# A change to a kernel

A Trainium2 kernel in raw Bass. Each change is traced through the code before it is run; then its result is given, and at the end why.

## The inputs

From the reference program:

~~~python
kernel_name = 'mk_seq_preln_d2_jaxref_r8_2044e9'
~~~

The reference program's inputs, by name, type and shape:

~~~text
L0_attn_hidden_states: float32 [8, 256, 128]
L0_attn_W_qkv: float32 [2048, 128]
L0_attn_conv_w: float32 [2048, 1, 4]
L0_attn_W_z: float32 [1024, 128]
L0_attn_W_b: float32 [16, 128]
L0_attn_W_a: float32 [16, 128]
L0_attn_dt_bias: float32 [16]
L0_attn_A_log: float32 [16]
L0_attn_norm_weight: float32 [64]
L0_attn_W_out: float32 [128, 1024]
L0_ffn_gate_w: float32 [8, 128]
L0_ffn_gate_b: float32 [8]
L0_ffn_w1: float32 [8, 128, 176]
L0_ffn_b1: float32 [8, 176]
L0_ffn_w3: float32 [8, 128, 176]
L0_ffn_b3: float32 [8, 176]
L0_ffn_w2: float32 [8, 176, 128]
L0_ffn_b2: float32 [8, 128]
L0_ffn_sw1: float32 [128, 176]
L0_ffn_sb1: float32 [176]
L0_ffn_sw3: float32 [128, 176]
L0_ffn_sb3: float32 [176]
L0_ffn_sw2: float32 [176, 128]
L0_ffn_sb2: float32 [128]
L1_attn_ln1_g: float32 [128]
L1_attn_ln1_b: float32 [128]
L1_attn_ln2_g: float32 [128]
L1_attn_ln2_b: float32 [128]
L1_attn_Wqkv: float32 [128, 384]
L1_attn_Wo: float32 [128, 128]
L1_attn_W1: float32 [128, 512]
L1_attn_b1: float32 [512]
L1_attn_W2: float32 [512, 128]
L1_attn_b2: float32 [128]
L1_ffn_shared_up: float32 [1, 128, 512]
L1_ffn_shared_down: float32 [1, 512, 128]
L1_ffn_routed_up: float32 [8, 128, 512]
L1_ffn_routed_down: float32 [8, 512, 128]
L1_ffn_router_w: float32 [128, 8]
~~~

## The kernel

This version passes the check below. Parts that the changes do not touch are left out, as marked.

~~~python
from contextlib import ExitStack
import numpy as np
import concourse.bass as bass
from concourse import mybir
F32 = mybir.dt.float32
BF16 = mybir.dt.bfloat16
ALU = mybir.AluOpType
ACT = mybir.ActivationFunctionType
X_AXIS = mybir.AxisListType.X
XY_AXIS = mybir.AxisListType.XY
P = 128
SEQS, SEQ = 8, 256
CH = SEQ // P
PAIRS, G = SEQS // 2, 2 * CH
KH, VH, DH = 8, 16, 64
# ... lines 16 to 19 left out
BATCH = 4
NB = VH // BATCH
# ... lines 22 to 38 left out
ATANH = [1.0 / k for k in (15, 13, 11, 9, 7, 5, 3)]
# ... lines 40 to 88 left out
class Steps:
    def __init__(self, engine, sem, seq, per_seq):
        self.engine, self.sem, self.seq, self.per_seq, self.n = engine, sem, seq, per_seq, 0
    def did(self, instruction):
        self.n += 1
        instruction.then_inc(self.sem, 1)
    def settle(self, but=0):
        if self.n > but:
            self.engine.wait_ge(self.sem, self.seq * self.per_seq + self.n - but)
def program(nc, t, out):
    with ExitStack() as ctx:
# ... lines 100 to 113 left out
        exp_a = sb("exp_a", [P, 2, VH])
# ... lines 115 to 137 left out
        def carve(phase, shape, at=None):
# ... lines 139 to 148 left out
        at = carve(1, [HEADS, P])
# ... lines 150 to 177 left out
        exp_out = sb("exp_out", [P, CH, 2 * VH])
        pre = sb("pre", [P, CH, 2 * VH])
        sp_s = sb("sp_s", [P, CH, 2 * VH])
        sp_z = sb("sp_z", [P, CH, 2 * VH])
        sp_p = sb("sp_p", [P, CH, 2 * VH])
        log_decay = [sb(f"log_decay{r}", [P, CH, VH]) for r in range(2)]
        log_beta = [sb(f"log_beta{r}", [P, CH, VH]) for r in range(2)]
# ... lines 185 to 193 left out
        kstate = w_eps
        qstate = carve(1, [VH, DH])
        gm = [inv[:, 16 * r:16 * (r + 1), :].rearrange("p i j -> p (i j)") for r in range(2)]
        gm += [xs32[:, 16 * r:16 * (r + 1), :].rearrange("p b d -> p (b d)") for r in range(2)]
        ssq = sb("ssq", [P, VH])
        o_rstd = sb("o_rstd", [P, VH])
        hzT = w_eps[:, :, :].rearrange("p (m a) d -> p m (a d)", a=2)
        logit = sb("logit", [P, G, E])
        rmax = sb("rmax", [P, G])
        rexp = sb("rexp", [P, G, E])
        rsum = sb("rsum", [P, G])
        score = sb("score", [P, G, E])
        biased = sb("biased", [P, G, E])
        top = sb("top", [P, G, 8])
        over2 = sb("over2", [P, G, E])
        is2 = sb("is2", [P, G, E])
        rank = sb("rank", [P, G, E])
        room = sb("room", [P, G])
        rw = sb("rw", [P, G, E + 1])
        gates = sb("gates", [P, G, E])
        rwT = sb("rwT", [P, G * P])
        hid0 = carve(2, [UP0, G * P])
        gate3 = [carve(2, [G * P]) for _ in range(3)]
        prod = [carve(2, [2, G * P])]
        pair_in = carve(2, [G, P])
        prod.append(carve(2, [2, G * P]))
        qk_tok = carve(2, [G * 2, AH, AP], at=AT_PAIR).rearrange("p (c q) h d -> p c q h d", q=2)
        qT = carve(2, [AG, G * P], at=AT_PAIR + G * 2 * AH * AP)
        kT = carve(2, [AG, G * P], at=AT_PAIR + G * 2 * AH * AP + AG * G * P)
        probsT = [carve(2, [4, 512]) for _ in range(2)]
        oT = [[carve(2, [512]) for _ in range(2)] for _ in range(2)]
        rot = carve(2, [2, AH, AD])
        rot2 = carve(2, [2, AH, AD])
        a_out = carve(2, [G, AH, AD])
        a_outT = carve(2, [G * P])
        x2 = carve(2, [G, P])
        h0 = carve(2, [G, P])
        xp = carve(2, [G, P])
        hid1 = [carve(2, [HT1, G * P]) for _ in range(2)]
        act_pad = sb("act_pad", [P, 1])
        pool_pad = sb("pool_pad", [P, 3])
        hT0 = sb("hT0", [P, G * P])[:, :]
        hT = carve(2, [G * P])
        hT_m = carve(2, [G * P])
        x_m = carve(2, [G, P])
        v_aug = carve(2, [G, AH, AV])
        a_den = sb("a_den", [P, G, AH])
        ps = ctx.enter_context(nc.psum_tensor("ps", [P, 8, 512], F32))
# ... lines 242 to 248 stand in the diff
            "ktok_psum ktok_ready vtok_psum vtok_ready gm_ready sum_psum dm_ready kk_psum at_ready pt_ready "
            "w1_in atc_ready atl_ready t2_ready tt_ready uc_ready um_blocks a32_psum x32_ready b32_psum u32_ready tt32_ready a64_psum x64_ready "
            "b64_psum u64_ready e_psum e_ready we_ready s_psum s_ready o_psum hz_ready hz_sq o_var o_rstd_ready "
            "merged hn_ready ks_psum r_ready qs_psum qs_done hzT_psum hzT_ready y_psum "
            "pair_loaded ln_var ln_rstd norm_scaled h_ready hT_psum hT_ready "
            "lg_psum shift_ready rexp_done rw_ready rwT_psum rwT_ready "
            "up_psum gate_done prod_ready hid_ready down_psum "
            "v_pad qkv_psum rot_ready vaug_ready qkT_psum qT_ready s_scores a_shifted max_ready "
            "q2_psum q2_ready st_psum probs_ready av_psum oT_ready oturn_psum aout_ready aoT_psum aoT_ready wo_psum xp_ready h_pool "
            "fup_psum fgelu fdown_psum mup_psum mgelu mdown_psum mlp_added mdown_used x_stored "
        ).split()
        s = {n: sem(n) for n in names}
        block = ctx.enter_context(nc.Block())
        def after(engine, name, count):
            if count > 0:
                engine.wait_ge(s[name], count)
        def stages(it):
            return 0 <= it < SEQS, 0 <= it + 1 < SEQS, 0 <= it + 2 < SEQS
        def squared(i):
            return dm[i % 2][:, 0:VH // 2, :].rearrange("p h (a d) -> p (h a) d", d=DH)
        def hz_slot(i, c):
            return hz[:, (CH * i + c) % 3, :, :]
        def up_bank(p, k):
            return 2 * (k % 3) if p > 0 else 3 * (k % 2)
        def prod_of(p, k):
            return (k // 2) % 2 if p > 0 else 0
        def over_heads(ap, n):
            return ap.unsqueeze(1).to_broadcast([ap.shape[0], n, ap.shape[1]])
        def over_last(ap, n):
            return ap.unsqueeze(2).to_broadcast([ap.shape[0], ap.shape[1], n])
        def over_last3(ap, n):
            return ap.unsqueeze(3).to_broadcast([ap.shape[0], ap.shape[1], ap.shape[2], n])
        def batch_of(ap, b):
            return ap.rearrange("p (g x a) -> p g x a", g=2, a=2)[:, :, b, :]
        def batch_rows(ap, c, b):
            return ap[:, VH * c:VH * (c + 1), :].rearrange("p (g x a) n -> p g x a n", g=2, a=2)[:, :, b, :, :]
        def tokens(dram, seq):
            return dram[bass.ds(seq, 1), :, :].rearrange("a (c p) d -> p (a c) d", p=P)
        def pair(dram, i):
            return dram[bass.ds(2 * i, 2), :, :].rearrange("a (c p) d -> p (a c) d", p=P)
        def conv_tile(f, m):
            return mix_qk[f % 2][:, m, :] if m < 2 * QK_TILES else mix_v[:, m - 2 * QK_TILES, :]
        @block.sync
        def _(sp):
            sp.dma_start(x_ln[:, :, :], tokens(t["x"], 0)).then_inc(s["ln_loaded"], 16)
            sp.dma_start(con[:, :], t["consts"]).then_inc(s["consts_in"], 16)
            sp.dma_start(w_ba[:, :], t["w_ba"]).then_inc(s["w_ba_in"], 16)
            sp.dma_start(w_mix, t["w_mix"]).then_inc(s["w_mix_in"], 16)
# ... lines 297 to 317 left out
                    sp.wait_ge(s["b64_psum"], 4 * SEQS)
                    sp.wait_ge(s["um_blocks"], QUADS * SEQS)
                    sp.dma_start(a_wqkv, t["a_wqkv"]).then_inc(s["w_c_in"], 16)
                    sp.dma_start(a_wo, t["a_wo"]).then_inc(s["w_c_in"], 16)
                    sp.dma_start(a_w1, t["a_w1"]).then_inc(s["w_c_in"], 16)
                    sp.dma_start(a_w2, t["a_w2"]).then_inc(s["w_c_in"], 16)
                    sp.dma_start(m_up[:, 0, :], t["shared_up"][0, :, :]).then_inc(s["w_d_in"], 16)
                    sp.dma_start(m_up[:, 1:E + 1, :], t["routed_up"]).then_inc(s["w_d_in"], 16)
                    sp.dma_start(m_down[:, 0, :, :], t["shared_down"]).then_inc(s["m_down_in"], 16)
                    sp.dma_start(m_down[:, 1:E + 1, :, :], t["routed_down"]).then_inc(s["m_down_in"], 16)
            sp.wait_ge(s["x1_stored"], 16 * SEQS)
            for it in range(PAIRS):
                if it + 1 < PAIRS:
                    sp.wait_ge(s["merged"], G * it + G)
                    sp.dma_start(pair_in[:, :, :], pair(out, it + 1)).then_inc(s["pair_loaded"], 16)
                if it > 0:
                    sp.wait_ge(s["mdown_used"], EXPERTS * it)
                    sp.dma_start(pair(out, it - 1), x_m[:, :, :]).then_inc(s["x_stored"], 16)
            sp.wait_ge(s["mdown_used"], EXPERTS * PAIRS)
            sp.dma_start(pair(out, PAIRS - 1), x_m[:, :, :]).then_inc(s["x_stored"], 16)
            sp.wait_ge(s["x_stored"], 16 * PAIRS)
        @block.gpsimd
        def _(pool):
            pool.memset(half_power[:, :], -0.5)
            pool.memset(act_pad[:, :], 0.0).then_inc(s["act_step"], 1)
            pool.memset(rw[:, :, E:E + 1], 1.0)
            pool.memset(pool_pad[:, 0:1], 0.0).then_inc(s["setup_pool"], 1)
            def cleared_tiles():
                pool.memset(um[:, :, :], 0.0).then_inc(s["tiles_cleared"], 1)
                pool.memset(tt[:, :, :], 0.0).then_inc(s["tiles_cleared"], 1)
            def scaled_w_out():
                pool.wait_ge(s["w_out_in"], 16)
                pool.wait_ge(s["small_in"], 16 * 6)
                pool.tensor_scalar(w_out[:, :, :], w_out[:, :, :], norm_w[:, 0:1], None, ALU.mult)\
                    .then_inc(s["norm_scaled"], 1)
            def weights_of_experts():
                for dst, name in ((w3[:, :], "w3"), (b1[:, :], "b1"), (b3[:, :], "b3"),
                                  (w2[:, :, :], "w2"), (gate_w[:, :], "gate_w")):
                    pool.dma_start(dst, t[name]).then_inc(s["w_b_in"], 16)
                pool.dma_start(gate_b[:, :], t["gate_b"].partition_broadcast(P)).then_inc(s["w_b_in"], 16)
                pool.memset(rwT[:, :], 0.0)
                pool.memset(w2r[:, :, :], 0.0)
                pool.memset(b2[:, :], 0.0).then_inc(s["w2r_cleared"], 1)
                pool.wait_ge(s["w2r_cleared"], 1)
                pool.dma_start(w2r[0:H1R, 0:E:2, :], t["w2r"][0:H1R, 0:E // 2, :]).then_inc(s["w_b_in"], 16)
                pool.dma_start(w2r[DH:DH + H1R, 1:E:2, :], t["w2r"][DH:DH + H1R, 0:E // 2, :]).then_inc(s["w_b_in"], 16)
                pool.dma_start(w2r[0:H1R, E, :], t["w2r"][0:H1R, E // 2, :]).then_inc(s["w_b_in"], 16)
                pool.dma_start(b2[0:E + 1, :], t["b2"]).then_inc(s["w_b_in"], 16)
            def inverse_root_of_norm(f):
# ... lines 367 to 372 stand in the diff
                    pool.wait_ge(s["logdec_ready"], n + 1)
                    after(pool, "uc_ready", n)
                if k == 2:
                    after(pool, "b32_psum", 2 * n)
                if k >= NB:
                    pool.wait_ge(s["sum_psum"], CH * NB * n + k - NB + 1)
                pool.tensor_tensor(gm[k % NB].rearrange("p (g a n) -> p g a n", g=2, a=2),
                                   upto.unsqueeze(1).unsqueeze(1).to_broadcast([P, 2, 2, P]),
                                   over_last3(batch_of(log_decay[n % 2][:, c, :], b), P), ALU.mult)\
                    .then_inc(s["gm_ready"], 1)
            def weighted(i, b):
                pool.wait_ge(s["e_ready"], 4 * i + b // 2 + 1)
                hs = slice(BATCH * b, BATCH * (b + 1))
                pool.tensor_tensor(w_eps[:, hs, :], eps[:, hs, :], over_last(ends[i % 2][:, 1, hs], DH), ALU.mult)\
                    .then_inc(s["we_ready"], 1)
            def root_of_squares(i, c):
                pool.wait_ge(s["o_var"], CH * i + c + 1)
                after(pool, "hn_ready", CH * i + c)
                pool.tensor_tensor(o_rstd[:, :], ssq[:, :], half_power[:, 0:VH], ALU.pow).then_inc(s["o_rstd_ready"], 1)
            def normalise(i, c):
                pool.wait_ge(s["o_rstd_ready"], CH * i + c + 1)
                pool.tensor_tensor(hz_slot(i, c), hz_slot(i, c), over_last(o_rstd[:, :], DH), ALU.mult)\
                    .then_inc(s["hn_ready"], 1)
            def unit_blocks(n, q):
                pool.wait_ge(s["uc_ready"], n + 1)
                after(pool, "e_psum", 4 * n)
                r = slice(BLOCK * q, BLOCK * (q + 1))
                pool.tensor_scalar(um[r, :, r], uc[r, :, :], -1.0, None, ALU.mult).then_inc(s["um_blocks"], 1)
            def inverse_root(i, k):
                lo, hi = NORMS[k]
# ... lines 403 to 408 stand in the diff
                if has_f:
                    inverse_root_of_norm(f)
                if it == -2:
                    pool.wait_ge(s["consts_in"], 16)
# ... lines 413 to 418 stand in the diff
                        weighted(i, b)
                if has_i:
                    root_of_squares(i, 0)
                    normalise(i, 0)
                if has_i:
                    root_of_squares(i, 1)
# ... lines 425 to 430 stand in the diff
                    unit_blocks(n, 3)
                    pool.wait_ge(s["um_blocks"], QUADS * n + 2)
                if it == SEQS - 2:
                    inverse_root(0, 0)
                    pool.wait_ge(s["ln_rstd"], 1)
                if has_f:
                    masked_decays(f, 0)
                    masked_decays(f, 1)
                    pool.wait_ge(s["gm_ready"], CH * NB * f + 2)
                if has_n:
                    unit_blocks(n, 0)
                    pool.wait_ge(s["um_blocks"], QUADS * n + 3)
                    unit_blocks(n, 1)
                    pool.wait_ge(s["um_blocks"], QUADS * n + 4)
                if has_f:
                    for k in range(2, NB + 1):
                        masked_decays(f, k)
                if it == -2:
                    cleared_tiles()
                    scaled_w_out()
                    weights_of_experts()
            me = Steps(pool, s["pool_step2"], 0, 0)
            def pair_layers(it, more):
                for k in range(1, 6):
                    inverse_root(it, k)
                pool.wait_ge(s["xp_ready"], it + 1)
                me.did(pool.tensor_tensor(x2[:, :, :], x2[:, :, :], xp[:, :, :], ALU.add))
                me.settle()
                pool.tensor_tensor(x2[:, :, :], x2[:, :, :], over_heads(a_b2[:, :], G), ALU.add)\
                    .then_inc(s["h_pool"], 1)
                inverse_root(it, 6)
                pool.wait_ge(s["h_ready"], it * N_LN + 7)
                pool.tensor_tensor(x2[:, :, :], x2[:, :, :], h_tok[:, :, :], ALU.add).then_inc(s["h_pool"], 1)
                if more:
                    inverse_root(it + 1, 0)
            pool.memset(v_aug[:, :, :, AD:AV], 0.0).then_inc(s["v_pad"], 1)
            pool.wait_ge(s["v_pad"], 1)
            pool.memset(v_aug[:, :, :, AD:AD + 1], 1.0)
            for it in range(PAIRS):
                pair_layers(it, it + 1 < PAIRS)
        @block.scalar
        def _(act):
            act.dma_start(conv_w[:, :, :], t["conv_w"]).then_inc(s["small_in"], 16)
            act.dma_start(dt_bias[:, :], t["dt_bias"].partition_broadcast(P)).then_inc(s["small_in"], 16)
            act.dma_start(a_log[:, :], t["A_log"].partition_broadcast(P)).then_inc(s["small_in"], 16)
            for j in range(2):
                act.dma_start(norm_w[DH * j:DH * (j + 1), :], t["norm_weight"].rearrange("(d a) -> d a", a=1))\
                    .then_inc(s["small_in"], 16)
# ... lines 479 to 484 left out
            act.wait_ge(s["act_step"], 1)
            act.activation(act_pad[:, :], act_pad[:, :], ACT.Exp, scale=0.0).then_inc(s["act_step"], 1)
            def exponentials_of_a():
                act.wait_ge(s["alog_split"], 2)
                act.activation(exp_a[:, :, :], exp_a[:, :, :], ACT.Exp).then_inc(s["setup_act"], 1)
# ... lines 490 to 493 left out
            def exponentials(f):
                act.wait_ge(s["exp_in_ready"], f + 1)
                after(act, "logdec_ready", f)
                act.activation(exp_out[:, :, :], exp_in[:, :, :], ACT.Exp).then_inc(s["exp_done"], 1)
            def decay_matrix(n, k):
                c, b = k // NB, k % NB
# ... lines 500 to 502 left out
                act.wait_ge(s["sum_psum"], CH * NB * n + k + 1)
                for h in range(BATCH):
                    v = (VH // 2) * (h // 2) + 2 * b + h % 2
                    ins = act.activation(dm[n % 2][:, VH * c + v, :], ps[:, k % 2, h * P:(h + 1) * P], ACT.Exp,
                                         bias=log_beta[n % 2][:, c, v:v + 1])
                ins.then_inc(s["dm_ready"], 1)
            def chunk_ends(n):
                act.wait_ge(s["gam_psum"], n + 1)
                after(act, "qs_done", 2 * (n - 1))
                after(act, "we_ready", NB * (n - 1))
# ... lines 513 to 541 left out
            def diagonal_blocks(n, c):
# ... lines 543 to 545 left out
                hi = NB if c == 0 else NB - 1
                act.wait_ge(s["at_ready"], CH * NB * n + NB * c + hi)
# ... lines 548 to 552 left out
            def solved32(n, c):
                act.wait_ge(s["a32_psum"], 2 * n + c + 1)
                after(act, "b32_psum", 2 * n)
                act.wait_ge(s["sum_psum"], CH * NB * (n + 1))
# ... lines 557 to 582 left out
            def solutions(i, c):
                if c == 0:
                    after(act, "o_psum", 4 * i)
                else:
                    act.wait_ge(s["o_psum"], 4 * i + 2)
                    act.wait_ge(s["we_ready"], NB * (i + 1))
# ... lines 589 to 758 left out
            def pair_layers(it, more):
# ... lines 760 to 767 left out
                def load_table(function):
                    act.wait_ge(s["act_step"], tables[0])
                    act.activation(act_pad[:, :], act_pad[:, :], function, scale=0.0).then_inc(s["act_step"], 1)
# ... lines 771 to 839 left out
        def _(pe):
# ... lines 841 to 862 left out
            def chunk_ends(n, f, has_f):
                if has_f:
                    pe.wait_ge(s["exp_in_ready"], f + 1)
                pe.wait_ge(s["logdec_ready"], n + 1)
                after(pe, "conv_done", NP * (n + 1))
                pe.matmul(ps[:, 2, 0:VH], upto, log_decay[n % 2][:, 1, :], start=True, stop=True)
                pe.matmul(ps[:, 2, VH:2 * VH], beyond, log_decay[n % 2][:, 0, :], start=True, stop=False)
                pe.matmul(ps[:, 2, VH:2 * VH], ident, log_beta[n % 2][:, 0, :], start=False, stop=True)\
                    .then_inc(s["gam_psum"], 1)
# ... lines 872 to 880 left out
            def project(f, p, n, has_n):
# ... lines 882 to 886 left out
                elif p < 2:
                    pe.wait_ge(s["dm_ready"], CH * NB * n + p + 7)
                elif p == 2:
                    pe.wait_ge(s["pt_ready"], CH * NB * (n + 1))
# ... lines 891 to 897 left out
            def decay_sums(n, k):
                if k < 2:
                    pe.wait_ge(s["conv_done"], NP * n + (0, 5)[k] + 1)
                else:
                    pe.wait_ge(s["dm_ready"], CH * NB * n + k - 1)
                if n == 0 and k == 0:
                    pe.wait_ge(s["setup_dve"], 2)
                pe.matmul(ps[:, k % 2, :].rearrange("p (h n) -> p h n", h=BATCH), causal_bf[:, 0, :],
                          over_heads(ident_bf[:, :], BATCH), start=True, stop=False, skip_group_check=True)
                pe.wait_ge(s["gm_ready"], CH * NB * n + k + 1)
                pe.matmul(ps[:, k % 2, :], beyond, gm[k % NB], start=False, stop=True, skip_group_check=True)\
                    .then_inc(s["sum_psum"], 1)
            def key_products(n, k):
                c, b = k // NB, k % NB
# ... lines 912 to 917 left out
                else:
                    pe.wait_ge(s["pt_ready"], CH * NB * n + k - 1)
# ... lines 920 to 925 left out
            def v_tokens(n, f, c, j, has_f):
# ... lines 927 to 932 left out
                elif c == 0:
                    pe.wait_ge(s["pt_ready"], CH * NB * (n + 1))
# ... lines 935 to 1004 left out
            def solve(i, c, g):
                if c == 0 and g == 0:
# ... lines 1007 to 1009 left out
                    if i + 1 < SEQS:
                        pe.wait_ge(s["pt_ready"], CH * NB * (i + 2))
# ... lines 1012 to 1031 left out
            def end_state(i):
                pe.wait_ge(s["ktok_ready"], i + 1)
                pe.wait_ge(s["we_ready"], NB * (i + 1))
# ... lines 1035 to 1081 left out
            def turn_first(i):
                pe.wait_ge(s["h_ready"], i * N_LN + 1)
                if i == 0:
                    pe.wait_ge(s["dm_ready"], CH * NB * SEQS)
# ... lines 1086 to 1109 left out
            for it in range(-2, SEQS):
# ... lines 1111 to 1209 left out
                if it == SEQS - 2:
# ... lines 1211 to 1213 left out
                    pe.wait_ge(s["pt_ready"], CH * NB * SEQS)
# ... lines 1215 to 1246 left out
            def pair_layers(it, more):
# ... lines 1248 to 1365 left out
                def turned_scores(u):
# ... lines 1367 to 1377 left out
                    for j in range(4):
# ... lines 1379 to 1381 left out
                        pe.matmul(out_j[:, :, 0:P], causal_bf[:, 0, :], over_heads(ident_bf[:, :], n),
# ... lines 1383 to 1486 left out
        def _(dve):
            dve.wait_ge(s["setup_pool"], 1)
            def constants_of_masks():
                dve.wait_ge(s["consts_in"], 16)
                dve.tensor_copy(ident_bf[:, :], ident).then_inc(s["setup_dve"], 1)
                dve.tensor_copy(causal_bf[:, :, :], over_heads(con[:, C_CAUSAL:C_CAUSAL + P], AG)).then_inc(s["setup_dve"], 1)
            def split_a_log():
                dve.wait_ge(s["small_in"], 16 * 6)
                dve.tensor_scalar(exp_a[:, 0, :], a_log[:, :], A_MOST, None, ALU.min).then_inc(s["alog_split"], 1)
                dve.tensor_scalar(exp_a[:, 1, :], a_log[:, :], A_MOST + 70.0, A_MOST, ALU.min, ALU.subtract)\
                    .then_inc(s["a_shifted"], 1)
                dve.wait_ge(s["a_shifted"], 1)
                dve.tensor_scalar(exp_a[:, 1, :], exp_a[:, 1, :], 0.0, None, ALU.max).then_inc(s["alog_split"], 1)
            def norm_before(me, src, chunks, prefix):
                lo, hi = chunks
                for c in range(lo, hi):
                    me.did(dve.bn_stats(stats[:, c, :], src[:, c, :]))
                me.settle()
                dve.memset(pad[:, :], 0.0)
                for c in range(lo, hi):
                    me.did(dve.bn_aggr(mv[:, c, :], stats[:, c, :]))
                me.settle()
                dve.tensor_scalar(var_eps[:, lo:hi], mv[:, lo:hi, 1], 1e-5, None, ALU.add).then_inc(s[prefix + "ln_var"], 1)
            def norm_after(me, src, dst, chunks, prefix, count):
                dve.wait_ge(s[prefix + "ln_rstd"], count)
                for c in range(*chunks):
                    ins = dve.tensor_scalar(dst[:, c, :], src[:, c, :], mv[:, c, 0:1], rstd[:, c:c + 1],
                                            ALU.subtract, ALU.mult)
                    if c < chunks[1] - 1:
                        me.did(ins)
                ins.then_inc(s[prefix + "h_ready"], 1)
            def prepare(me, f, part):
                if part == 0:
                    dve.wait_ge(s["ln_loaded"], 16 * f + 16)
                    norm_before(me, x_ln, (0, CH), "d_")
                else:
                    after(dve, "d_hT_psum", f)
                    norm_after(me, x_ln, h_tok, (0, CH), "d_", f + 1)
            def convolve(me, f, p):
                dve.wait_ge(s["seeded"], f * MIX + 2 * p + 2)
                for sh in range(1, TAPS):
                    if sh > 1:
                        me.settle()
                    for j in range(2):
                        m = 2 * p + j
                        ins = dve.scalar_tensor_tensor(
                            conv_tile(f, m)[:, sh:SEQ], ps[:, PAIR_BANK[p], j * SEQ:(j + 1) * SEQ - sh],
                            conv_w[:, m, TAPS - 1 - sh:TAPS - sh], conv_tile(f, m)[:, sh:SEQ], ALU.mult, ALU.add)
                        if sh < TAPS - 1:
                            me.did(ins)
                ins.then_inc(s["conv_done"], 1)
# ... lines 1538 to 1587 stand in the diff
                dve.wait_ge(s["dm_ready"], CH * NB * n + k + 1)
                if k == 0:
                    after(dve, "a64_psum", 4 * n)
                lo, hi = KK_BANKS[k % 2]
                qk = ps[:, lo:hi + 1, 0:2 * P].rearrange("p g (q n) -> p g q n", q=2)
                d = batch_rows(dm[n % 2], c, b)
                dve.tensor_tensor(batch_rows(at, c, b),
                                  qk[:, :, 1:2, :].to_broadcast([P, 2, 2, P]), d, ALU.mult).then_inc(s["at_ready"], 1)
                dve.tensor_tensor(d, qk[:, :, 0:1, :].to_broadcast([P, 2, 2, P]), d, ALU.mult).then_inc(s["pt_ready"], 1)
            def last_diagonal_blocks(n):
                dve.wait_ge(s["at_ready"], CH * NB * (n + 1))
                after(dve, "b32_psum", 2 * n)
                after(dve, "um_blocks", QUADS * n)
                hs = slice(VH, 2 * VH)
                for q in range(QUADS):
                    r = slice(BLOCK * q, BLOCK * (q + 1))
                    dve.tensor_copy(atc[r, hs, :].rearrange("p (g y) n -> p g y n", g=2)[:, :, 2 * NB - 2:2 * NB, :],
                                    at[r, hs, r].rearrange("p (g y) n -> p g y n", g=2)[:, :, 2 * NB - 2:2 * NB, :])\
                        .then_inc(s["atl_ready"], 1)
            def steps_of_inverse(me, n, first, last):
                if first == 0:
                    dve.wait_ge(s["atc_ready"], 2 * QUADS * (n + 1))
                    dve.wait_ge(s["atl_ready"], QUADS * (n + 1))
                    assert me.n == 0
                    me.did(dve.transpose(inv, atc[:, :, :].rearrange("p b i -> p i b")))
                for j in range(max(first, 1), last):
                    rows = BLOCK - 1 - j
                    tmp = inv_tmp[:, 0:rows * j].rearrange("p (i c) -> p i c", c=j)
                    me.settle()
                    me.did(dve.tensor_tensor(tmp, inv[:, j + 1:BLOCK, j:j + 1].to_broadcast([P, rows, j]),
                                             inv[:, j:j + 1, 0:j].to_broadcast([P, rows, j]), ALU.mult))
                    me.settle()
                    me.did(dve.tensor_tensor(inv[:, j + 1:BLOCK, 0:j], inv[:, j + 1:BLOCK, 0:j], tmp, ALU.subtract))
            def turned_inverse(me, n):
                me.did(dve.memset(inv.rearrange("p i j -> p (i j)")[:, 0:BLOCK * BLOCK:BLOCK + 1], -1.0))
                me.settle()
                assert me.n == INV_STEPS, me.n
                if n == 0:
                    dve.wait_ge(s["tiles_cleared"], 2)
                dve.transpose(tt[:, :, 0:BLOCK].rearrange("p b j -> p j b"), inv.rearrange("p i j -> p j i"))\
                    .then_inc(s["tt_ready"], 1)
                dve.transpose(uc.rearrange("p b i -> p i b"), inv).then_inc(s["uc_ready"], 1)
            def g16(i, hs):
                return over_last(ends[i % 2][:, 0, hs], DH)
            def halves(bank):
                return ps[:, bank, :].rearrange("p (h d) -> p h d", d=DH)
            def gated(me, i, c, g):
                hs = slice(8 * g, 8 * (g + 1))
                if g == 0:
# ... lines 1637 to 1639 left out
                if c == 1:
                    me.did(dve.tensor_tensor(qstate[:, hs, :], o, qstate[:, hs, :], ALU.add))
                    me.settle()
                    o = qstate[:, hs, :]
                dve.scalar_tensor_tensor(hz_slot(i, c)[:, hs, :], o, DH ** -0.5, hz_slot(i, c)[:, hs, :], ALU.mult, ALU.mult)\
                    .then_inc(s["hz_ready"], 1)
            def sum_squares(me, i, c):
                dve.wait_ge(s["hz_sq"], CH * i + c + 1)
                after(dve, "o_rstd_ready", CH * i + c)
                me.did(dve.tensor_reduce(ssq[:, :], squared(i), X_AXIS, ALU.add))
                me.settle()
                dve.tensor_scalar(ssq[:, :], ssq[:, :], 1.0 / DH, 1e-6, ALU.mult, ALU.add).then_inc(s["o_var"], 1)
            def residual(i, c):
# ... lines 1653 to 1656 left out
                dve.tensor_tensor(x_res[:, c, :], ps[:, 6 + c, 0:P], x_in[:, c, :], ALU.add)\
                    .then_inc(s["x_updated"], 1)
            def take_state(me, i):
                for g in range(2):
# ... lines 1661 to 1664 left out
                    me.did(dve.tensor_tensor(kstate[:, hs, :], halves((7, 5)[g]), g16(i, hs), ALU.mult))
                    me.settle()
                    dve.tensor_tensor(v_tok[:, 1, hs, :], v_tok[:, 1, hs, :], kstate[:, hs, :], ALU.subtract)\
                        .then_inc(s["r_ready"], 1)
            def query_state(me, i):
                for g in range(2):
                    hs = slice(8 * g, 8 * (g + 1))
                    dve.wait_ge(s["qs_psum"], 2 * i + g + 1)
                    dve.tensor_tensor(qstate[:, hs, :], halves((6, 7)[g]), g16(i, hs), ALU.mult)\
                        .then_inc(s["qs_done"], 1)
            def first_norm(me, i, part):
                if part == 0:
# ... lines 1677 to 1680 left out
            def route(me, it, k, with_bias):
# ... lines 1682 to 1684 left out
                me.settle()
# ... lines 1686 to 1688 left out
                me.did(dve.tensor_reduce(rsum[:, :], rexp[:, :, :], X_AXIS, ALU.add))
                me.settle()
                me.did(dve.reciprocal(rsum[:, :], rsum[:, :]))
                me.settle()
                me.did(dve.tensor_tensor(score[:, :, :], rexp[:, :, :], over_last(rsum[:, :], E), ALU.mult))
                me.settle()
                chosen = score
                if with_bias:
                    me.did(dve.tensor_tensor(biased[:, :, :], score[:, :, :], over_heads(gate_b[:, :], G), ALU.add))
                    me.settle()
                    chosen = biased
                dve.memset(pad[:, :], 0.0)
                for c in range(G):
                    me.did(dve.max(top[:, c, :], chosen[:, c, :]))
                me.settle()
                second = top[:, :, 1:2].to_broadcast([P, G, E])
                me.did(dve.tensor_tensor(over2[:, :, :], chosen[:, :, :], second, ALU.is_gt))
                me.did(dve.tensor_tensor(is2[:, :, :], chosen[:, :, :], second, ALU.is_equal))
                me.settle()
                me.did(dve.tensor_tensor_scan(rank[:, :, :].rearrange("p c e -> p (c e)"), reset,
                                              is2[:, :, :].rearrange("p c e -> p (c e)"), 0.0, ALU.mult, ALU.add))
                me.did(dve.tensor_reduce(room[:, :], over2[:, :, :], X_AXIS, ALU.add))
                me.settle()
                me.did(dve.tensor_scalar(room[:, :], room[:, :], -1.0, 2.0, ALU.mult, ALU.add))
                me.settle()
                me.did(dve.tensor_tensor(rank[:, :, :], rank[:, :, :], over_last(room[:, :], E), ALU.is_le))
                me.settle()
                me.did(dve.tensor_tensor(is2[:, :, :], is2[:, :, :], rank[:, :, :], ALU.mult))
                me.settle()
                me.did(dve.tensor_tensor(is2[:, :, :], is2[:, :, :], over2[:, :, :], ALU.add))
                me.settle()
                chosen_weights = rw[:, :, 0:E] if k == 0 else gates[:, :, :]
                dve.tensor_tensor(chosen_weights, score[:, :, :], is2[:, :, :], ALU.mult).then_inc(s["rw_ready"], 1)
            def product_of_tile(p, k):
                dve.wait_ge(s["gate_done"], p * UP0 + k + 1)
                if k % 2 == 0 and k >= (4 if p > 0 else 2):
                    dve.wait_ge(s["hid_ready"], p * UP0 // 2 + k // 2 - (1 if p > 0 else 0))
                dve.scalar_tensor_tensor(prod[prod_of(p, k)][:, k % 2, :], ps[:, up_bank(p, k), :],
                                         b1[:, UP_ORDER[k]:UP_ORDER[k] + 1], gate3[k % 3], ALU.add, ALU.mult)\
                    .then_inc(s["prod_ready"], 1)
            me = Steps(dve, s["first_step"], 0, 0)
            for it in range(-2, SEQS):
                has_i, has_n, has_f = stages(it)
                i, n, f = it, it + 1, it + 2
                lanes = Steps(dve, s["inv_step"], n, INV_STEPS)
                if has_f:
                    prepare(me, f, 0)
                if has_n:
                    products(me, n, 0)
                if has_f:
                    prepare(me, f, 1)
                if it == -2:
                    constants_of_masks()
                    split_a_log()
                if has_n:
                    products(me, n, 1)
                    products(me, n, 2)
                if has_f:
                    exponents(me, f)
# ... lines 1748 to 1762 stand in the diff
                    last_diagonal_blocks(n)
                if it == SEQS - 1:
                    product_of_tile(0, 4)
                if has_i and i > 0:
                    residual(i - 1, 1)
                if has_n:
                    steps_of_inverse(lanes, n, 0, 9)
                if has_i:
                    gated(me, i, 0, 0)
                    gated(me, i, 0, 1)
                if it == SEQS - 1:
                    product_of_tile(0, 5)
                if has_n:
                    steps_of_inverse(lanes, n, 9, 13)
                if has_i:
                    take_state(me, i)
                if it == SEQS - 1:
                    product_of_tile(0, 6)
                if has_i:
                    query_state(me, i)
                if it == SEQS - 1:
                    product_of_tile(0, 7)
                if has_i:
                    sum_squares(me, i, 0)
                if it == SEQS - 1:
                    route(me, 0, 0, True)
                if has_n:
                    steps_of_inverse(lanes, n, 13, 18)
                if has_n:
                    steps_of_inverse(lanes, n, 18, 22)
                if has_i:
                    gated(me, i, 1, 0)
                    gated(me, i, 1, 1)
                if it == SEQS - 1:
                    product_of_tile(0, 8)
                if has_n:
                    steps_of_inverse(lanes, n, 22, 27)
                if has_i:
                    sum_squares(me, i, 1)
                if has_n:
                    steps_of_inverse(lanes, n, 27, BLOCK - 1)
                    turned_inverse(lanes, n)
                if it == SEQS - 1:
                    product_of_tile(0, 9)
                if has_i:
                    residual(i, 0)
                if it == SEQS - 1:
                    product_of_tile(0, 10)
# ... lines 1811 to 1827 left out
            me2 = Steps(dve, s["dve_step2"], 0, 0)
            def pair_layers(it, more):
                me = me2
                def accumulate(p, e, bank):
# ... lines 1832 to 1834 left out
                    if e == 0:
                        after(dve, "x_stored", 16 * p)
                        dve.tensor_tensor(x_m[:, :, :], ps[:, bank, :].rearrange("p (c d) -> p c d", c=G), x2[:, :, :], ALU.add)\
                            .then_inc(s["mdown_used"], 1)
                        return
                    for c in range(G):
                        ins = dve.scalar_tensor_tensor(x_m[:, c, :], ps[:, bank, c * P:(c + 1) * P],
                                                       gates[:, c, e - 1:e], x_m[:, c, :], ALU.mult, ALU.add)
# ... lines 1843 to 1856 left out
                for half in range(2):
                    chunks = range(CH * half, CH * (half + 1))
                    for c in chunks:
                        dve.wait_ge(s["down_psum"], it * G + c + 1)
                        me.did(dve.tensor_tensor(x2[:, c, :], pair_in[:, c, :], ps[:, 7 - c % 2, 0:P], ALU.add))
                    for e in range(E):
                        for c in chunks:
                            me.settle(0 if e == E - 1 and c == chunks[-1] else CH - 1)
                            o = ps[:, DOWN0[c] + e % 2, (e // 2) * P:(e // 2 + 1) * P]
                            ins = dve.scalar_tensor_tensor(x2[:, c, :], o, rw[:, c, e:e + 1], x2[:, c, :], ALU.mult, ALU.add)
# ... lines 1867 to 1878 left out
                for c in range(G):
# ... lines 1880 to 1888 left out
                    me.did(dve.tensor_tensor(rot[:, :, :, :], qk, cos, ALU.mult))
                    for o in range(2):
                        me.did(dve.tensor_tensor(rot2[:, :, :, o::2], qk[:, :, :, 1 - o::2], sin[:, :, :, o::2], ALU.mult))
                    me.settle()
                    dve.tensor_tensor(qk_tok[:, c, :, :, 0:AD], rot[:, :, :, :], rot2[:, :, :, :], ALU.add)\
# ... lines 1894 to 1908 left out
                for c in range(G):
                    dve.wait_ge(s["oturn_psum"], it * G + c + 1)
                    av = ps[:, c, :].rearrange("p (h d) -> p h d", d=AV)
                    me.did(dve.reciprocal(a_den[:, c, :], av[:, :, AD]))
                    me.settle()
                    ins = dve.tensor_tensor(a_out[:, c, :, :], av[:, :, 0:AD], over_last(a_den[:, c, :], AD), ALU.mult)
# ... lines 1915 to 1918 left out
                dve.tensor_tensor(xp[:, :, :], ps[:, 0, :].rearrange("p (c d) -> p c d", c=G), h0[:, :, :], ALU.add)\
# ... lines 1920 to 1926 left out
                dve.tensor_tensor(x2[:, :, :], ps[:, 4, :].rearrange("p (c d) -> p c d", c=G), x2[:, :, :], ALU.add)\
# ... lines 1928 to 2007 left out
~~~

## The check

Each version is built for the chip and then run in the instruction-level simulator with its race detector on. The run must end, and the outputs must be finite and agree with the reference within bounds. A version can fail by a data race, a semaphore race, a deadlock, NaN or inf, wrong values, a read of memory that it has not written, or a refusal by the build. The simulator fills memory that was never written with NaN and refuses most reads of bytes that still belong to an earlier tile.

## Change 1, to the kernel above

~~~diff
--- before.py
+++ after.py
@@ -242,7 +242,7 @@
         names = (
             "consts_in small_in w_ba_in w_mix_in w_z_in w_out_in tiles_cleared w_b_in w_c_in w_d_in m_down_in w2r_cleared setup_pool setup_dve setup_act "
             "alog_split "
-            "act_step dve_step first_step inv_step dve_step2 pool_step2 "
+            "act_step decay_step recip_ready dve_step first_step inv_step dve_step2 pool_step2 "
             "x_loaded ln_loaded x_updated x1_stored d_ln_var d_ln_rstd d_h_ready d_hT_psum d_hT_ready "
             "ba_psum exp_in_ready exp_done logdec_ready mix_psum seeded "
             "conv_done qk_silu v_silu z_psum z_done gam_psum gam_ready "
@@ -367,6 +367,41 @@
                 pool.wait_ge(s["d_ln_var"], f + 1)
                 pool.tensor_tensor(rstd[:, 0:CH], var_eps[:, 0:CH], half_power[:, 0:CH], ALU.pow)\
                     .then_inc(s["d_ln_rstd"], 1)
+            def log_decays(steps, i):
+                u = exp_out[:, :, :]
+                ld = log_decay[i % 2][:, :, :]
+                pool.wait_ge(s["recip_ready"], i + 1)
+                steps.did(pool.tensor_tensor(sp_s[:, :, :], sp_s[:, :, :], u, ALU.mult))
+                steps.settle()
+                steps.did(pool.tensor_tensor(sp_z[:, :, :], sp_s[:, :, :], sp_s[:, :, :], ALU.mult))
+                steps.settle()
+                steps.did(pool.tensor_scalar(sp_p[:, :, :], sp_z[:, :, :], ATANH[0], None, ALU.mult))
+                for a in ATANH[1:]:
+                    steps.settle()
+                    steps.did(pool.tensor_scalar(sp_p[:, :, :], sp_p[:, :, :], a, None, ALU.add))
+                    steps.settle()
+                    steps.did(pool.tensor_tensor(sp_p[:, :, :], sp_p[:, :, :], sp_z[:, :, :], ALU.mult))
+                steps.settle()
+                steps.did(pool.tensor_scalar(sp_p[:, :, :], sp_p[:, :, :], 1.0, 2.0, ALU.add, ALU.mult))
+                steps.settle()
+                steps.did(pool.tensor_tensor(sp_p[:, :, :], sp_p[:, :, :], sp_s[:, :, :], ALU.mult))
+                steps.did(pool.tensor_scalar(pre[:, :, :], pre[:, :, :], 0.0, None, ALU.max))
+                steps.settle()
+                steps.did(pool.tensor_tensor(sp_p[:, :, :], sp_p[:, :, :], pre[:, :, :], ALU.add))
+                steps.settle()
+                after(pool, "gm_ready", CH * NB * (i - 1))
+                after(pool, "gam_psum", i - 1)
+                after(pool, "dm_ready", CH * NB * (i - 1))
+                if i == 0:
+                    pool.wait_ge(s["setup_act"], 1)
+                steps.did(pool.tensor_scalar(log_beta[i % 2][:, :, :], sp_p[:, :, 0:VH], -1.0, None, ALU.mult))
+                steps.did(pool.tensor_tensor(ld, sp_p[:, :, VH:2 * VH], over_heads(exp_a[:, 0, :], CH), ALU.mult))
+                steps.settle()
+                steps.did(pool.tensor_scalar(ld, ld, 1e4, -1.0, ALU.min, ALU.mult))
+                steps.settle()
+                steps.did(pool.tensor_tensor(ld, ld, over_heads(exp_a[:, 1, :], CH), ALU.mult))
+                steps.settle()
+                pool.tensor_scalar(ld, ld, -200.0, None, ALU.max).then_inc(s["logdec_ready"], 1)
             def masked_decays(n, k):
                 c, b = k // NB, k % NB
                 if k == 0:
@@ -403,6 +438,7 @@
                 pool.wait_ge(s["ln_var"], i * N_LN + k + 1)
                 pool.tensor_tensor(rstd[:, lo:hi], var_eps[:, lo:hi], half_power[:, lo:hi], ALU.pow)\
                     .then_inc(s["ln_rstd"], 1)
+            decays = Steps(pool, s["decay_step"], 0, 0)
             for it in range(-2, SEQS):
                 has_i, has_n, has_f = stages(it)
                 i, n, f = it, it + 1, it + 2
@@ -413,6 +449,8 @@
                 if has_n:
                     for k in range(5, CH * NB):
                         masked_decays(n, k)
+                if has_f:
+                    log_decays(decays, f)
                 if has_i:
                     after(pool, "y_psum", CH * i)
                     for b in range(NB):
@@ -425,6 +463,8 @@
                     normalise(i, 1)
                 if has_n:
                     pool.wait_ge(s["gm_ready"], CH * NB * (n + 1))
+                    if has_f:
+                        pool.wait_ge(s["logdec_ready"], f + 1)
                     after(pool, "hn_ready", CH * (i + 1))
                     unit_blocks(n, 2)
                     pool.wait_ge(s["um_blocks"], QUADS * n + 1)
@@ -1538,50 +1578,18 @@
             def exponents(me, i):
                 dve.wait_ge(s["ba_psum"], i + 1)
                 after(dve, "exp_done", i)
+                after(dve, "logdec_ready", i)
                 ba = ps[:, 2, BA_AT:BA_AT + CH * 2 * VH].rearrange("p (c n) -> p c n", c=CH)
                 me.did(dve.tensor_scalar(pre[:, :, 0:VH], ba[:, :, 0:VH], -1.0, None, ALU.mult))
                 me.did(dve.tensor_tensor(pre[:, :, VH:2 * VH], ba[:, :, VH:2 * VH], over_heads(dt_bias[:, :], CH), ALU.add))
                 me.settle()
                 dve.scalar_tensor_tensor(exp_in[:, :, :], pre[:, :, :], -1.0, pre[:, :, :], ALU.mult, ALU.min)\
                     .then_inc(s["exp_in_ready"], 1)
-            def log_decays(me, i, part):
-                u = exp_out[:, :, :]
-                ld = log_decay[i % 2][:, :, :]
-                if part == 0:
-                    dve.wait_ge(s["exp_done"], i + 1)
-                    me.did(dve.tensor_scalar(sp_s[:, :, :], u, 2.0, None, ALU.add))
-                    me.settle()
-                    me.did(dve.reciprocal(sp_s[:, :, :], sp_s[:, :, :]))
-                    me.settle()
-                if part == 1:
-                    me.did(dve.tensor_tensor(sp_s[:, :, :], sp_s[:, :, :], u, ALU.mult))
-                    me.settle()
-                    me.did(dve.tensor_tensor(sp_z[:, :, :], sp_s[:, :, :], sp_s[:, :, :], ALU.mult))
-                    me.settle()
-                    me.did(dve.tensor_scalar(sp_p[:, :, :], sp_z[:, :, :], ATANH[0], None, ALU.mult))
-                    for a in ATANH[1:]:
-                        me.settle()
-                        me.did(dve.scalar_tensor_tensor(sp_p[:, :, :], sp_p[:, :, :], a, sp_z[:, :, :], ALU.add, ALU.mult))
-                if part == 2:
-                    me.settle()
-                    me.did(dve.scalar_tensor_tensor(sp_p[:, :, :], sp_p[:, :, :], 1.0, sp_s[:, :, :], ALU.add, ALU.mult))
-                    me.did(dve.tensor_scalar(pre[:, :, :], pre[:, :, :], 0.0, None, ALU.max))
-                    me.settle()
-                    me.did(dve.scalar_tensor_tensor(sp_p[:, :, :], sp_p[:, :, :], 2.0, pre[:, :, :], ALU.mult, ALU.add))
-                    me.settle()
-                    after(dve, "gm_ready", CH * NB * (i - 1))
-                    after(dve, "gam_psum", i - 1)
-                    after(dve, "dm_ready", CH * NB * (i - 1))
-                    if i == 0:
-                        dve.wait_ge(s["setup_act"], 1)
-                    me.did(dve.tensor_scalar(log_beta[i % 2][:, :, :], sp_p[:, :, 0:VH], -1.0, None, ALU.mult))
-                    me.did(dve.tensor_tensor(ld, sp_p[:, :, VH:2 * VH], over_heads(exp_a[:, 0, :], CH), ALU.mult))
-                    me.settle()
-                    me.did(dve.tensor_scalar(ld, ld, 1e4, -1.0, ALU.min, ALU.mult))
-                    me.settle()
-                    me.did(dve.tensor_tensor(ld, ld, over_heads(exp_a[:, 1, :], CH), ALU.mult))
-                    me.settle()
-                    dve.tensor_scalar(ld, ld, -200.0, None, ALU.max).then_inc(s["logdec_ready"], 1)
+            def reciprocals(me, i):
+                dve.wait_ge(s["exp_done"], i + 1)
+                me.did(dve.tensor_scalar(sp_s[:, :, :], exp_out[:, :, :], 2.0, None, ALU.add))
+                me.settle()
+                dve.reciprocal(sp_s[:, :, :], sp_s[:, :, :]).then_inc(s["recip_ready"], 1)
             def products(me, n, k):
                 c, b = k // NB, k % NB
                 dve.wait_ge(s["kk_psum"], CH * NB * n + k + 1)
@@ -1748,15 +1756,11 @@
                 if has_n:
                     products(me, n, 3)
                 if has_f:
-                    log_decays(me, f, 0)
+                    reciprocals(me, f)
                 if has_n:
                     products(me, n, 4)
-                if has_f:
-                    log_decays(me, f, 1)
                 if has_n:
                     products(me, n, 5)
-                if has_f:
-                    log_decays(me, f, 2)
                 if has_n:
                     products(me, n, 6)
                     products(me, n, 7)
~~~

### Trace

1. Diff order.
 - Names: adds `decay_step` and `recip_ready`.
 - Pool: new `log_decays(steps, i)` touches `sp_s`, `sp_z`, `sp_p`, `pre`, `exp_out`, `exp_a`, `log_beta[i % 2]` and `log_decay[i % 2]`.
 - Pool: new counter `decays`.
 - Pool loop: `log_decays(decays, f)` after `masked_decays(n, 5..7)` and before `weighted(i, b)`.
 - Pool loop: a wait on `logdec_ready` `f + 1` before `unit_blocks(n, 2)`.
 - DVE: `exponents` gains `after(dve, "logdec_ready", i)`; `log_decays` shrinks to `reciprocals`.
 - DVE loop: one call replaces parts 0, 1 and 2.

2. Semaphores. The printed names come to roughly 140 with the two new ones, under the 256 of the Trainium skill's overview. `decay_step` gets 1+1+1+12+1+2+1+2+1+1 = 23 increments per sequence, 184 over eight. With seq=0 and per_seq=0, each settle waits for the full running count, and only Pool increments it. `recip_ready` goes 1..8 from DVE alone. `logdec_ready` changes its producer entirely: the DVE increment is deleted and Pool has the only one. No semaphore has mixed producers.

3. Operands. All are SBUF tiles, so the GPSIMD ban on PSUM is not touched. The new ops are `tensor_tensor` and `tensor_scalar` with mult, add, min and max. Pool already runs broadcast `tensor_tensor` in `masked_decays` and one-op `tensor_scalar` in `unit_blocks`. The two-op forms (`1.0, 2.0, ALU.add, ALU.mult` and `1e4, -1.0, ALU.min, ALU.mult`) are new on Pool; the Trainium skill does not list a restriction. The fused `scalar_tensor_tensor` was split, and reciprocal stays on DVE. A small doubt remains.

4. Arithmetic. Old step: p = (p + a)·z; new: add a, settle, multiply by z. The same. Old end: (p+1)·s, then 2·that + max(pre,0). New: (p+1)·2, times s, plus pre. Doubling is exact in fp32. The `ld` chain has the same operations. The values agree.

5. Same-engine order on Pool. The GPSIMD page warns that consecutive Pool instructions are no barrier between cores. Each dependent pair has a settle: `sp_s` before `sp_z`, `sp_z` before `sp_p`, add before multiply. The `pre` max is issued beside `sp_p *= sp_s` with no overlap, and both settle before the sum. `log_beta` and the first `ld` write also have a settle after them. The final max carries `logdec_ready`, and the settle before it covers everything earlier.

6. Can DVE overwrite `pre` or `sp_s` while Pool still uses them? i=0: the waits are zero and no prior user exists. i=1: `exponents` waits `logdec_ready` >= 1 before writing `pre`. `reciprocals` waits `exp_done` >= 2, and Act's `exponentials(1)` waits `logdec_ready` >= 1 first, so `sp_s` is free. i=7: the same with 7. Pool's `pre` write comes after `recip_ready` i+1, itself after `exp_done` i+1 and `exp_in_ready` i+1, the completion of the last DVE reader of `pre`. The added wait in `exponents` closes the new cross-engine hazard.

7. `exp_out`: Act writes it after `logdec_ready` i; Pool reads it after `recip_ready` i+1, whose chain includes `exp_done`. The DVE reader completes before the first `did`'s producer increments `recip_ready`. Pool's read completes before the next `logdec_ready`. Ordered both ways.

8. `log_decay` and `log_beta`, slot i%2. For i=2 the previous holder is sequence 0. The waits are `gm_ready` >= 8, `gam_psum` >= 1 and `dm_ready` >= 8, covering Pool's masked reads, PE's chunk-end matmuls and Act's biases. For i=7 they are 48, 6, 48. Consumers of the new values: `masked_decays(f, 0)` waits `logdec_ready` f+1, and PE `chunk_ends` waits n+1. Act's bias read waits `sum_psum`, behind `gm_ready`, behind `logdec_ready`. `exp_a` is covered by `setup_act` at i=0, incremented by Act's only printed exp over both halves.

9. Do removed DVE waits leave something uncovered? The block waited on old `gm_ready`, `gam_psum`, `dm_ready` and `setup_act`. DVE writes `inv`, which aliases `gm[0]` and `gm[1]`. That write follows `atl_ready`, behind `at_ready` 8(n+1), behind `dm_ready` and `sum_psum` of the current sequence, a stronger chain. Bank 2: `chunk_ends` still waits `exp_in_ready` f+1 after the DVE read. For `mv`, the next `bn_aggr` follows the earlier `ba_psum` wait in `exponents`, behind the normalised h; the hT part of that chain is not printed in full, but `exponents` itself is retained along with its settle.

10. Deadlock question: Pool now blocks on `recip_ready` f+1 before `weighted(i)`. Act's `solutions(i, 1)` waits `we_ready` 4(i+1). If Act's `exponentials(f)` stood behind it, there would be a cycle. The Act loop is left out. However PE `solve(i, 0, 0)` waits `pt_ready` 8(i+2), all products of n. In the passing code DVE reached products(n, 4..7) only after `exp_done` f+1. So `exponentials(f)` cannot stand behind anything needing `e_ready` of i, and `weighted(i)` itself needs `e_ready`. Pool's delayed work was already later than the DVE point where `reciprocals(f)` now stands.

11. First trip, it=-2: DVE runs prepare, split, `exponents(0)`, and reciprocals; Pool has finished `inverse_root_of_norm(0)` beforehand, so the norm proceeds. `log_decays(0)` needs `recip_ready` 1 and `setup_act` 1, neither from later Pool work in the printed lines. `masked_decays(0, 0)` needed `logdec_ready` 1 before too, so clears and weight loads are not newly stuck behind a different gate.

12. Middle trip, it=1 (i=1, n=2, f=3): DVE `exponents(3)` waits `logdec_ready` 3, from Pool's trip it=0. Pool's `masked_decays(2, 5..7)` need `sum_psum` up to 20, from decay sums k=0..3. DVE reaches reciprocals after products(2,3), needing `dm_ready` 20. Then `gam_psum` >= 2 and `dm_ready` >= 16 are earlier-sequence counts. No cycle. Last f=7 at it=5; at it=6 `has_f` is false, so both the call and the added wait disappear.

13. The `Steps` totals for `first_step` shrink, but its settles use the running count and the assertion on `INV_STEPS` concerns `lanes` alone. `norm_before` and `convolve` keep their own settles.

14. Weighing: no printed access is unordered. The riskiest is DVE's next write of `pre`, now against Pool's in-place max; `after(dve, "logdec_ready", i)` closes it. Leftover risk lies in the unseen Act and PE loops and in the two-op Pool forms. The forecast is that this version passes.

Verdict before the run: it passes the check (chance of passing: 88 in 100).

### Result

The version passed the check.

## Why change 1 passed

A near version failed with a data race:

~~~text
RaceCondition: Serialization hazard (Pool instruction with Q7 core 4 reading SBUF partitions 64-79 then Pool instruction with Q7 core 0 reading SBUF partitions 64-79): the earlier instruction is Pool instruction #83 and engine Pool is only synchronized with Pool instructions through #82 when the current instruction issues; two Q7 cores both reading, or both writing, the same 16 SBUF partitions at the same time can corrupt data and hang the Pool engine (seen on trn2 hardware). Make the Pool engine wait for the earlier instruction's completion before it issues the current one.
Earlier instruction:
[cut]
~~~

From that version to this one:

~~~diff
--- before.py
+++ after.py
@@ -464,4 +464,6 @@
                 if has_n:
                     pool.wait_ge(s["gm_ready"], CH * NB * (n + 1))
+                    if has_f:
+                        pool.wait_ge(s["logdec_ready"], f + 1)
                     after(pool, "hn_ready", CH * (i + 1))
                     unit_blocks(n, 2)
~~~

The weakest spot is trip `it == -1`, where n = 0 and f = 1 and `has_i` is false. There `log_decays(decays, f)` ends Pool's work just before `unit_blocks(n, 2)`. Its final `ld` max covers all 128 partitions from start 0, so core 4 reads partitions 64-79. `unit_blocks(n, 2)` reads `uc[r, :, :]` with r starting at 64. Cores are counted from the operand's start, so core 0 reads 64-79.

The surrounding waits do not cover that max. `gm_ready` counts only `masked_decays`, issued earlier. `uc_ready` comes from DVE. `after(pool, "hn_ready", CH * (i + 1))` has count 0 and waits for nothing.

The line `pool.wait_ge(s["logdec_ready"], f + 1)` waits for the max itself. The near version lacks exactly this. Its message names core 4 then core 0 on 64-79, with Pool synchronized only through #82, so #83 is likely the final max of `log_decays(1)`, because the settle before it covers its predecessors.

Before the change, `masked_decays(n, 7)` was the last such instruction, and the `gm_ready` wait protected it. In trips with `has_i`, `normalise(i, 1)` comes last and the `hn_ready` wait covers it. The rule is the message's, which reports the hazard on trn2; the chip is not run here.

The trace in hindsight. One sentence of step 2 is false as written: "No semaphore has mixed producers" holds for the three semaphores discussed there, but `act_step` is incremented by Pool's `memset` of `act_pad` and by Act's activations, in code that the change does not touch. Steps 5 to 8 support the pass by settling the chain and the `pre`, `exp_out` and slot reuse, and the counts of steps 2 and 8 recompute (23 and 184; 48, 6, 48). The trace nevertheless misses the closest risk: step 1 lists the wait on `logdec_ready` `f + 1` before `unit_blocks(n, 2)`, and no later step asks what it protects. Step 5 stops at the end of `log_decays`, and step 14 ranks `pre` as riskiest. Steps 9 and 10 rest partly on left-out PE and Act lines. The pass settles, for this simulator, the doubts about the two-op Pool forms and a deadlock.

To carry over. When work moves onto Pool, find the next Pool instruction whose operands start at another partition, in the trips where optional stages are skipped, and check that a wait covers the last moved instruction itself.
